# A change to a kernel

A Trainium2 kernel in raw Bass. Each change is traced through the code before it is run; then its result is given, and at the end why.

## The inputs

From the reference program:

~~~python
kernel_name = 'mk_prb_d1_jaxref_r8_a4b6ab'
~~~

The reference program's inputs, by name, type and shape:

~~~text
L0_attn_hidden_states: float32 [4, 256, 256]
L0_attn_w_qkv: float32 [256, 8192]
L0_attn_w_z: float32 [256, 4096]
L0_attn_w_b: float32 [256, 32]
L0_attn_w_a: float32 [256, 32]
L0_attn_w_out: float32 [4096, 256]
L0_attn_conv_w: float32 [8192, 4]
L0_attn_dt_bias: float32 [32]
L0_attn_A_log: float32 [32]
L0_attn_norm_weight: float32 [128]
L0_ffn_router_w: float32 [256, 8]
L0_ffn_w1: float32 [8, 256, 1024]
L0_ffn_w2: float32 [8, 512, 256]
L0_ffn_w_gate: float32 [256, 1024]
L0_ffn_w_up: float32 [256, 1024]
L0_ffn_w_down: float32 [1024, 256]
~~~

## The kernel

This version passes the check below. Parts that the changes do not touch are left out, as marked.

~~~python
from contextlib import ExitStack
import concourse.bass as bass
from concourse import mybir
F32 = mybir.dt.float32
F32R = mybir.dt.float32r
I32 = mybir.dt.int32
U32 = mybir.dt.uint32
ALU = mybir.AluOpType
ACT = mybir.ActivationFunctionType
P = 128
B, S, D = 4, 256, 256
T = B * S
NT = T // P
KD = D // P
HK, HV = 16, 32
REP = HV // HK
E, F = 8, 512
ES = 1024 // F
EA = E + ES
FJ = F // P
KS = 4
NBLK = 2 + 2 * REP
BH = B * REP
NM = BH * 2
C32, C64 = 32, 64
EC = 384
EPS_L2 = 1e-6
EPS_RMS = 1e-6
EPS_LN = 1e-5
LOG1P = 15
def at_least(eng, sem, per_group, group, count):
    value = group * per_group + count
    if isinstance(value, int) and value <= 0:
        return
    eng.wait_ge(sem, value)
def build(nc, x, w_heads, w_out, w_b, w_a, dt_bias, A_log, norm_w, router_w, w_up, w_down, out):
    n_dram = nc.dram_tensor("n_scratch", (4, REP * B * 3, C32, C32), F32).ap()
    r_dram = nc.dram_tensor("r_scratch", (4, 2 * REP * B, C32, C32), F32).ap()
    rt_dram = nc.dram_tensor("rt_scratch", (4, 2 * REP * B, C32, C32), F32).ap()
    eg_dram = nc.dram_tensor("eg_scratch", (HK, REP * B * EC), F32).ap()
    with ExitStack() as ctx:
        def sb(name, shape, dt=F32, where=ctx):
            return where.enter_context(nc.sbuf_tensor(name, shape, dt))
        def sem(name, where=ctx):
            return where.enter_context(nc.semaphore(name))
# ... lines 46 to 64 left out
        NB = 2 * T // P + E - 1
        xs_dram = nc.dram_tensor("xs_scratch", (NB * P, D), F32).ap()
        ys_dram = nc.dram_tensor("ys_scratch", (NB * P, D), F32).ap()
        with ExitStack() as c2:
# ... lines 69 to 116 left out
            pg = [c2.enter_context(nc.psum_tensor(f"pg{i}", [P, 512], F32)) for i in range(2)]
            pu = [c2.enter_context(nc.psum_tensor(f"pu{i}", [P, 512], F32)) for i in range(2)]
            pd = [c2.enter_context(nc.psum_tensor(f"pd{i}", [P, 512], F32)) for i in range(2)]
            px = [c2.enter_context(nc.psum_tensor(f"px{i}", [P, 512], F32)) for i in range(2)]
# ... lines 121 to 156 left out
            DVE_XN, ACT_STD = 2 * NT + 4, 1
            ACT_XT, ACT_XHI = ACT_STD + 4, ACT_STD + 8
            N_LO = DVE_XN + 4
            SHARED = [(s, j, half) for s in range(ES) for half in range(2) for j in range(FJ)]
            NS = len(SHARED)
            ROUTED = 16 + 2 * NT
            N_ABS, N_SP = 2, 17
            with nc.Block() as block:
# ... lines 165 to 234 left out
                    def split(s):
                        gp.wait_ge(w_hi, s + 1)
                        if s:
                            gp.wait_ge(u_full, s * NS // ES)
                        gp.tensor_tensor(w1lo[:], w1a[:, E - ES + s], w1hi[:].bitcast(F32), ALU.subtract).then_inc(w_lo, 1)
# ... lines 240 to 253 left out
                    def hi(s):
                        a.wait_ge(shared_in[s], 32)
                        if s:
                            a.wait_ge(u_full, s * NS // ES)
                        a.copy(w1hi[:], w1a[:, E - ES + s]).then_inc(w_hi, 1)
# ... lines 259 to 292 left out
                    def turned(j):
                        a.wait_ge(ht_full, j + 1)
                        if j > 1:
                            a.wait_ge(y_full, j - 1)
                        a.copy(hbT[j % 2], pd[j % 2][:]).then_inc(ht_made, 1)
# ... lines 298 to 307 left out
                    def step(ins):
                        count[0] += 1
                        ins.then_inc(route, 1)
                        v.wait_ge(route, count[0])
# ... lines 312 to 352 left out
                    def soften(ins):
                        done[0] += 1
                        ins.then_inc(decay, 1)
                        v.wait_ge(decay, done[0])
# ... lines 357 to 383 left out
                    def add(n):
                        v.wait_ge(d_full, n + 1)
                        if n == 0:
                            v.wait_ge(acc_in, 1)
                        if n >= NT // 2:
                            v.wait_ge(d_added, n - NT // 2 + 1)
                        t = 2 * n % NT
                        v.tensor_tensor(acc[:, t:t + 2, :].rearrange("p t d -> p (t d)"), pd[n % 2][:],
                                        acc[:, t:t + 2, :].rearrange("p t d -> p (t d)"), ALU.add).then_inc(d_added, 1)
# ... lines 393 to 437 left out
                    def turned(j):
                        v.wait_ge(xt_full, j + 1)
                        if j > 1:
                            v.wait_ge(u_full, NS + j - 1)
                        v.tensor_copy(xsT[j % 2][:], px[0][:, 0:D].rearrange("p (k t) -> p k t", k=KD)).then_inc(xt_made, 1)
                    def result(j):
                        v.wait_ge(y_full, j + 1)
                        if j > 1:
                            v.wait_ge(ys_out[j % 2], 16 * (j // 2))
                        v.tensor_copy(yb[j % 2], px[1][:, 0:D]).then_inc(y_made, 1)
# ... lines 448 to 465 left out
                def _(te):
# ... lines 467 to 516 left out
                    def turn_rows(j):
                        te.wait_ge(xs_in[j % NT], 16 * (j // NT + 1))
                        if j:
                            te.wait_ge(xt_made, j)
                        else:
                            te.wait_ge(decay, 1)
                        for k in range(KD):
                            ins = te.transpose(px[0][:, k * P:(k + 1) * P], xn[:, j % NT, k * P:(k + 1) * P], ident)
                        ins.then_inc(xt_full, 1)
                    def block_up(j, e):
                        te.wait_ge(xt_made, j + 1)
                        for bank, f0, made, released in ((pg, 0, g_full, silu_done), (pu, F, u_full, h_made)):
                            te.wait_ge(released, NS + j - 1)
                            for k in range(KD):
                                ins = te.matmul(bank[j % 2][:], xsT[j % 2][:, k, :],
                                                w1a[:, bass.ds(e, 1), k, f0:f0 + F].rearrange("p o f -> p (o f)"),
                                                start=(k == 0), stop=(k == KD - 1))
                            ins.then_inc(made, 1)
                    def turn_hidden(j):
                        te.wait_ge(h_made, NS + j + 1)
                        if j > 1:
                            te.wait_ge(ht_made, j - 1)
                        else:
                            te.wait_ge(d_added, NT)
                        for i in range(FJ):
                            ins = te.transpose(pd[j % 2][:, i * P:(i + 1) * P], hb[j % 2][:, i * P:(i + 1) * P], ident)
                        ins.then_inc(ht_full, 1)
                    def block_down(j, e):
                        te.wait_ge(ht_made, j + 1)
                        if j:
                            te.wait_ge(y_made, j)
                        else:
                            te.wait_ge(route, ROUTED)
                        for i in range(FJ):
                            ins = te.matmul(px[1][:, 0:D], hbT[j % 2][:, i * P:(i + 1) * P],
                                            w2a[:, bass.ds(e, 1), i, :].rearrange("p o d -> p (o d)"),
                                            start=(i == 0), stop=(i == FJ - 1))
                        ins.then_inc(y_full, 1)
# ... lines 555 to 557 left out
                    te.matmul(pR[:, 0:NT * E], earlier[:], either[:], start=True, stop=True)
                    te.matmul(pR[:, NT * E:2 * NT * E], every[:], either[:], start=True, stop=True).then_inc(counted, 1)
                    for n in range(2, 8):
                        up(n)
# ... lines 562 to 583 left out
        with ExitStack() as c3:
# ... lines 585 to 598 left out
            sqe = [sb(f"sqe{i}", [P, NT], F32, c3) for i in range(2)]
            rk2 = sb("rk2", [P, NT], F32, c3)
            wneg = sb("wneg", [P, NT, REP], F32, c3)
            ssk = sb("ssk", [P, NT], F32, c3)
            nm = [sb(f"nm{i}", [P, BH, 2, EC], F32, c3) for i in range(2)]
            halves = [sb(f"halves{i}", [P, NM * C64], F32, c3) for i in range(2)]
            rb = halves[0][C64:P].rearrange("p (i c) -> p i c", c=C32)
            prod = halves[1][C64:P, 0:256]
            rbt = halves[1][C64:P].rearrange("p (i c) -> p i c", c=C32)
            t64 = halves[1][0:C64].rearrange("p (m t) -> p m t", t=C64)
            rf = sb("rf", [P, NM, P], F32, c3)
            zz = sb("zz", [P, NM, P], F32, c3)
            p2 = zz[C64:P, :, 0:C64]
            p1 = sb("p1", [P, NM, C32], F32, c3)
            tc2 = p1
# ... lines 614 to 619 left out
            pj = [c3.enter_context(nc.psum_tensor(f"pj{i}", [P, 2, S], F32)) for i in range(2)]
            pk1 = c3.enter_context(nc.psum_tensor("pk1", [P, 2, S], F32))
            pk2 = c3.enter_context(nc.psum_tensor("pk2", [P, 2, P], F32))
            ra = [c3.enter_context(nc.psum_tensor(f"ra{i}", [P, 512], F32)) for i in range(2)]
            rv = [c3.enter_context(nc.psum_tensor(f"rv{i}", [P, 512], F32)) for i in range(2)]
# ... lines 625 to 641 left out
            r_out = sem("inverse_blocks_out", c3)
            rb_in = sem("blocks_in", c3)
            elim = sem("elimination_step", c3)
# ... lines 645 to 651 left out
            o_sq = sem("output_squared", c3)
            f_step = sem("norm_factor_step", c3)
            f_root = sem("norm_factor_root", c3)
            acc_step = sem("acc_first_head", c3)
            init = sem("heads_init", c3)
            out_sem = sem("out_written", c3)
            NELIM = 2 * (C32 - 2) + 2
            ORDER = ("Z0 SO Z1 SQ Z2 K0 Z3 K1 P4 OUT0 K2 P5 OUT1 P6 OUT2 P7 OUT3 K3 LA1 OUT4 LA2 P0 OUT5 P1 LB1_0 LB1_1 LB2_0 OUT6 "
                     "LB2_1 OUT7 P2 U1_0 U1_1 N21_0 N21_1 U2_0 U2_1 VT0 O0 P3 O1 VT1 O2 VT2 O3 VT3").split()
            ORDER_A = ("SQ Z0 Z1 E0 E1 SO Z2 Z3 P4 W P5 SK S4 E2 S5 P6 P7 E3 LA1 S6 LA2 P0 S7 LB1_0 LB1_1 LB2_0 P1 LB2_1 S0 U1_0 U1_1 "
                       "S1 U2_0 U2_1 P2 VT0 O0 P3 O1 S2 VT1 O2 VT2 O3 S3 VT3").split()
            ORDER_V = ("D0 SO D1 SQ K0 D2 K1 OUT0 P4 OUT1 D3 P5 K2 OUT2 P6 OUT3 P7 K3 OUT4 P0 OUT5 OUT6 OUT7 P1 N21_0 N21_1 P2 O0 O1 "
                       "P3 O2 O3").split()
            RING_A = {"LA1": 1, "LA2": 1, "LB1": 2, "LB2": 2, "U1": 2, "U2": 2, "VT": 4}
            RING_V = {"SQ": 1, "N21": 2, "O": 4, "SO": 1, "OUT": 8}
            def kind(item):
                return item.split("_")[0] if "_" in item else (item if item in ("LA1", "LA2", "SQ", "SK", "SO", "W") else item.rstrip("0123456789"))
            EARLY = {"W", "P0", "P1", "P2", "P3", "S0", "S1", "S2", "S3"}
            FRONT = {"P", "S", "SQ", "SK", "K", "D", "E", "VT"}
            TAIL = {"SO", "OUT"}
            VTAIL = RING_V["SO"] + RING_V["OUT"]
            AFIRST, VFIRST = RING_A["VT"], RING_V["SQ"]
            APER, VPER = sum(RING_A.values()), sum(RING_V.values())
            class Iteration:
                def __init__(self, b, odd, order, early=True, front=True, back=True, tail=True, behind=None):
                    def present(order):
                        return [i for i in order if (early if i in EARLY else front if kind(i) in FRONT else
                                                    tail if kind(i) in TAIL else back)]
# ... lines 680 to 688 left out
                    def before(i):
                        if i < 0:
                            return 0, 0
                        v = VFIRST + VPER * i - (VTAIL if i else 0) - (RING_V["SQ"] if i == NG else 0)
                        return AFIRST + APER * i, v
# ... lines 694 to 702 left out
                def p(self, item):
                    return self.pbase + self.ppos[item] + 1
                def a(self, item):
                    return self.abase + self.apos[item] + 1
                def v(self, item):
                    return self.vbase + self.vpos[item] + 1
                def a_before(self, item):
                    if isinstance(self.b, int) and self.b <= 0:
                        return AFIRST if self.b == 0 and kind(item) in FRONT else 0
                    return AFIRST + APER * (self.b - 1) + FULL_A[item] + 1
                def v_before(self, item):
                    if isinstance(self.b, int) and self.b <= 0:
                        return VFIRST if self.b == 0 and kind(item) in FRONT else 0
                    return VFIRST - VTAIL + VPER * (self.b - 1) + FULL_V[item] + 1
            FULL_A = {i: n for n, i in enumerate([i for i in ORDER if kind(i) in RING_A])}
            FULL_V = {i: n for n, i in enumerate([i for i in ORDER if kind(i) in RING_V])}
            NG = HK
            PER_PIECES = 12
# ... lines 721 to 737 left out
            def number(item):
                return int(item.split("_")[1]) if "_" in item else int(item[len(kind(item)):])
            def piece(j):
                return (j % 2, j // 2) if j < 4 else (j // 2, j % 2)
            def piece_of(it, item):
                if kind(item) == "Z":
                    return it.b, it.odd, 8 + number(item)
                j = number(item)
                return (it.b + 2, it.odd, j) if j < 4 else (it.b + 1, 1 - it.odd, j)
            def col(half_):
                return slice(half_ * 512, (half_ + 1) * 512)
            block = c3.enter_context(nc.Block())
            @block.sync
            def _(sp):
                def load_weights(n):
                    at_least(sp, head_w_hi, 1, n, 0)
                    at_least(sp, head_w_lo, 2, n, 0)
                    sp.dma_start(wraw[:], w_heads[bass.ds(n, 1)].rearrange("o p f -> p (o f)")).then_inc(head_w_in, 16)
                def load_decays(n):
                    at_least(sp, nm_made, 16, n, 0)
                    sp.dma_start(eg[:].rearrange("p r b s -> p (r b s)"),
                                 eg_dram[bass.ds(n, 1), :].rearrange("o n -> (o n)").partition_broadcast(P)).then_inc(eg_in, 16)
                def load_w_out(n, it):
                    sp.wait_ge(v_free, it.v("OUT7"))
                    sp.dma_start(wo[:], w_out[bass.ds(n, 1)].rearrange("o p r d -> p (o r) d")).then_inc(wo_in, 16)
                def blocks_out(n, par):
                    at_least(sp, nm_made, 16, n, 16)
                    for q in range(4):
                        first = C32 * q
                        cols = nm[par][first:first + C32].rearrange("p m w e -> p (m w e)").rearrange("p (k s) -> p k s", s=S)
                        sp.dma_start(n_dram[q].rearrange("k i x -> i k x"), cols[:, :, first:first + C32]
                                     ).then_inc(blocks_out_sem, 16)
                    at_least(sp, blocks_out_sem, 64, n, 64)
                    at_least(sp, r_out, 32, n, 0)
                    for c in range(2):
                        sp.dma_start(rb[2 * NM * c:2 * NM * (c + 1)],
                                     n_dram.rearrange("q (m k) i x -> k q m (i x)", k=3)[c]).then_inc(rb_in, 16)
                def blocks_back(n, it):
                    if isinstance(n, int) and n == 0:
                        sp.wait_ge(init, 3)
                    sp.wait_ge(elim, NELIM * n + NELIM - 1)
                    for c in range(2):
                        sp.dma_start(r_dram[:, c * BH:(c + 1) * BH].rearrange("q m i x -> q m (i x)"),
                                     rb[2 * NM * c:2 * NM * (c + 1)]).then_inc(r_out, 16)
                    sp.wait_ge(elim, NELIM * n + NELIM)
                    for c in range(2):
                        sp.dma_start(rt_dram[:, c * BH:(c + 1) * BH].rearrange("q m i x -> q m (i x)"),
                                     rbt[2 * NM * c:2 * NM * (c + 1)]).then_inc(rt_out, 16)
                    sp.wait_ge(r_out, 32 * n + 32)
                    at_least(sp, a_full, 1, it.a_before("U2_1"), 0)
                    for q in range(4):
                        rows = slice(C32 * q, C32 * (q + 1))
                        src = r_dram[q].rearrange("m i c -> i m c")
                        sp.dma_start(rf[rows, :, C32 * q:C32 * (q + 1)], src).then_inc(back_in, 16)
                    sp.wait_ge(rt_out, 32 * n + 32)
                    for q, tile in enumerate((t64[0:C32, :, 0:C32], t64[C32:C64, :, C32:C64], tc2[C64:C64 + C32])):
                        sp.dma_start(tile, rt_dram[q].rearrange("m i c -> i m c")).then_inc(turned_in, 16)
                load_decays(0)
                sp.dma_start(wo[:], w_out[0]).then_inc(wo_in, 16)
                def run(it):
                    b = it.b
                    if "W" in it.items:
                        load_weights(b + 2)
                    if "LA1" in it.items:
                        blocks_back(b, it)
                    if "K3" in it.items:
                        blocks_out(b + 1, 1 - it.odd)
                        if "W" in it.items:
                            load_decays(b + 2)
                    if "OUT7" in it.vpos and "O3" in it.vpos:
                        load_w_out(b, it)
                    if "OUT7" in it.vpos and "O3" not in it.vpos:
                        out_v = out.rearrange("b (h p) d -> p (b h) d", p=P)
                        for t in range(0, NT, 4):
                            sp.wait_ge(v_free, it.v(f"OUT{t + 3}"))
                            sp.dma_start(out_v[:, t:t + 4, :], acc[:, t:t + 4, :]).then_inc(out_sem, 16)
                        sp.wait_ge(out_sem, 32)
                iterations(sp, run, ORDER_A + ORDER_V)
            @block.gpsimd
            def _(gp):
                def split_lo(n, par, it):
                    gp.wait_ge(head_w_in, 16 * n + 16)
                    if "Z3" in it.ppos:
                        gp.wait_ge(pj_full, it.p("Z3"))
                    at_least(gp, conv_step, 24, n, -24)
                    at_least(gp, elim, NELIM, n, -NELIM)
                    gp.tensor_copy(taps[par][:], wraw[:, KD * NBLK * P:].rearrange("p (c k) -> p c k", k=KS)).then_inc(head_w_lo, 1)
                    gp.wait_ge(head_w_hi, n + 1)
                    gp.tensor_tensor(wlo[par][:], wraw[:, 0:KD * NBLK * P].rearrange("p (k f) -> p k f", k=KD),
                                     whi[par][:].bitcast(F32), ALU.subtract).then_inc(head_w_lo, 1)
                def eliminate(n, it):
                    gp.wait_ge(rb_in, 32 * n + 32)
                    if "W" in it.items:
                        gp.wait_ge(head_w_lo, 2 * n + 4)
                    at_least(gp, rt_out, 32, n, 0)
                    gp.memset(rb.rearrange("p i c -> p (i c)")[:, 0:C32 * C32:C32 + 1], 1.0).then_inc(elim, 1)
                    count = 1
                    for t in range(C32 - 2, 0, -1):
                        w = C32 - 1 - t
                        tmp = prod[:, 0:t * w].rearrange("p (i c) -> p i c", c=w)
                        gp.wait_ge(elim, n * NELIM + count)
                        gp.tensor_tensor(tmp, rb[:, 0:t, t:t + 1].to_broadcast([4 * NM, t, w]),
                                         rb[:, t:t + 1, t + 1:].to_broadcast([4 * NM, t, w]), ALU.mult).then_inc(elim, 1)
                        gp.wait_ge(elim, n * NELIM + count + 1)
                        gp.tensor_tensor(rb[:, 0:t, t + 1:], rb[:, 0:t, t + 1:], tmp, ALU.add).then_inc(elim, 1)
                        count += 2
                    gp.wait_ge(elim, n * NELIM + count)
                    gp.tensor_copy(rbt, rb.rearrange("p i c -> p c i")).then_inc(elim, 1)
                gp.memset(rf[:], 0.0).then_inc(init, 1)
                gp.memset(t64, 0.0).then_inc(init, 1)
                gp.wait_ge(init, 2)
                gp.memset(prod, 0.0).then_inc(init, 1)
                gp.wait_ge(init, 3)
                for i in range(2 * NT):
                    gp.indirect_dma_start(out=yg[i], out_offset=None, in_=ys_dram,
                                          in_offset=bass.IndirectOffsetOnAxis(ap=posi[:, i:i + 1], axis=0)).then_inc(gathered, 16)
                gp.wait_ge(gathered, 2 * NT * 16)
                def run(it):
                    if "W" in it.items:
                        split_lo(it.b + 2, it.odd, it)
                    if "K3" in it.items:
                        eliminate(it.b + 1, it)
                iterations(gp, run, ["W", "K3"])
            @block.scalar
            def _(a):
                def split_hi(n, par, it):
                    a.wait_ge(head_w_in, 16 * n + 16)
                    if "Z3" in it.ppos:
                        a.wait_ge(pj_full, it.p("Z3"))
                    a.copy(whi[par][:], wraw[:, 0:KD * NBLK * P].rearrange("p (k f) -> p k f", k=KD)).then_inc(head_w_hi, 1)
                def tap(it, item):
                    n, par, j = piece_of(it, item)
                    a.wait_ge(pj_full, it.p(item))
                    if j == 0:
                        a.wait_ge(head_w_lo, 2 * n + 1)
                    at_least(a, silu_made, 8, n, j - 1)
                    a.activation(conv[j % 2][:], it.pbank[item][:], ACT.Copy,
                                 scale=taps[par][:, piece(j)[0], KS - 1:KS]).then_inc(tap_made, 1)
                def silu(n, it, q):
                    a.wait_ge(conv_step, 24 * n + 3 * (q + 1))
                    if q < 4:
                        blk, half = piece(q)
                        at_least(a, kk_full, B, n, 0)
                        a.activation(kq[:, 2 * half:2 * half + 2, blk, :], conv[q % 2][:], ACT.Silu).then_inc(silu_made, 1)
                    else:
                        at_least(a, a_full, 1, it.a_before("VT3"), 0)
                        a.activation(vT[:, q // 2 - 2, col(q % 2)], conv[q % 2][:].rearrange("p b s -> p (b s)"),
                                     ACT.Silu).then_inc(silu_made, 1)
                def gate(it, item):
                    j = number(item)
                    at_least(a, v_free, 1, it.v_before("O3"), 0)
                    a.wait_ge(pj_full, it.p(item))
                    a.activation(zs[:, j // 2, col(j % 2)], it.pbank[item][:].rearrange("p b s -> p (b s)"),
                                 ACT.Silu).then_inc(z_made, 1)
                def run(it):
                    b, odd, items = it.b, it.odd, it.items
                    n, par = b + 1, 1 - odd
                    for item in items:
# ... lines 896 to 916 left out
                            a.wait_ge(small, 3 * n + 1)
                            at_least(a, a_free, 1, it.a_before("VT3"), 0)
                            a.activation(ssk[:], sk[:], ACT.Sqrt).then_inc(sk_made, 1)
                        elif item == "LA1":
                            a.wait_ge(a_full, it.a(item))
                            bank = it.abank[item]
                            a.copy(p1[C32:C64].rearrange("p m t -> p (m t)"), bank[C32:C64, :])
                            a.copy(p1[C64 + C32:P].rearrange("p m t -> p (m t)"), bank[C64 + C32:P, :]).then_inc(a_free, 1)
                        elif item == "LA2":
                            a.wait_ge(a_full, it.a(item))
                            bank = it.abank[item][:].rearrange("p (m t) -> p m t", t=C32)
                            a.copy(rf[0:C32, :, C32:C64], bank[0:C32])
                            a.copy(t64[C32:C64, :, 0:C32], bank[C32:C64])
                            a.copy(rf[C64:C64 + C32, :, C64 + C32:P], bank[C64:C64 + C32]).then_inc(a_free, 1)
                        elif k == "LB2":
                            i = number(item)
                            a.wait_ge(a_full, it.a(item))
                            a.copy(rf[0:C64, 8 * i:8 * i + 8, C64:P],
                                   it.abank[item][0:C64].rearrange("p (m t) -> p m t", t=C64)).then_inc(a_free, 1)
                        elif k == "LB1":
                            i = number(item)
                            if isinstance(b, int) and b == 0 and i == 0:
                                a.wait_ge(mixed, 2 * NT)
                            a.wait_ge(a_full, it.a(item))
                            a.copy(p2[:, 8 * i:8 * i + 8, :], it.abank[item][C64:P].rearrange("p (m t) -> p m t", t=C64)).then_inc(a_free, 1)
                        elif k in ("U1", "U2"):
                            i, c = number(item), int(k == "U2")
                            a.wait_ge(a_full, it.a(item))
                            a.copy(zz[:, c * BH + 4 * i:c * BH + 4 * i + 4, :], it.abank[item][:].rearrange("p (m t) -> p m t", t=P)).then_inc(a_free, 1)
                        elif k == "VT":
                            i = number(item)
# ... lines 948 to 950 left out
                            for r in range(REP):
                                for c in range(2):
                                    ins = a.activation(vn[:, c * BH + 2 * i + r, :], it.abank[item][:, (2 * r + c) * P:(2 * r + c + 1) * P],
                                                       ACT.Copy, scale=ssk[:, 2 * i + c:2 * i + c + 1])
                            ins.then_inc(a_free, 1)
                        elif k == "O":
                            i = number(item)
# ... lines 958 to 967 left out
            def _(v):
                def convolve(it, item):
                    n, par, j = piece_of(it, item)
                    v.wait_ge(tap_made, 8 * n + j + 1)
                    for s in range(1, KS):
                        if s > 1:
                            v.wait_ge(conv_step, 24 * n + 3 * j + s - 1)
                        y = conv[j % 2][:, :, s:S]
                        v.scalar_tensor_tensor(out=y, in0=it.pbank[item][:, :, 0:S - s],
                                               scalar=taps[par][:, piece(j)[0], KS - 1 - s:KS - s], in1=y,
                                               op0=ALU.mult, op1=ALU.add).then_inc(conv_step, 1)
                def decays(n, b_):
                    if b_ == 0:
                        v.wait_ge(eg_in, 16 * n + 16)
                    for r in range(REP):
                        decay = eg[:, r, b_, 0:S]
                        v.tensor_tensor_scan(decay, decay, start[:, 0:S], 0.0, ALU.mult, ALU.add).then_inc(decay_made, 1)
                def key_scales(n, it, par):
                    bank = it.vbank["SQ"]
                    v.wait_ge(v_full, it.v("SQ"))
# ... lines 988 to 991 left out
                    v.tensor_scalar(sqe[par][:].rearrange("p (b c) -> p b c", c=2), sums[:, :, 1, :], EPS_L2, EPS_RMS * P,
                                    ALU.add, ALU.mult).then_inc(v_free, 1)
                    v.wait_ge(small, 3 * n + 1)
                    v.reciprocal(rk2[:], sk[:]).then_inc(small, 1)
                    v.wait_ge(small, 3 * n + 2)
                    v.scalar_tensor_tensor(out=wneg[:], in0=beta[:, bass.ds(n, 1), :, :].rearrange("p o t r -> p (o t) r"),
                                           scalar=-1.0, in1=rk2[:].unsqueeze(2).to_broadcast([P, NT, REP]),
                                           op0=ALU.mult, op1=ALU.mult).then_inc(small, 1)
                def decayed(n, par, b_):
                    if b_ == 0:
                        v.wait_ge(small, 3 * n + 3)
                    v.wait_ge(kk_full, B * n + b_ + 1)
                    v.wait_ge(cross_made, 2 * B * n + 2 * b_ + 2)
                    for c, bank, lo, hi, at in ((0, pk1, 0, S, P), (1, pk2, S, EC, 0)):
                        w = hi - lo
                        for r in range(REP):
                            bh = b_ * REP + r
                            v.scalar_tensor_tensor(out=nm[par][:, bh, :, lo:hi], in0=bank[:], scalar=wneg[:, 2 * b_ + c, r:r + 1],
                                                   in1=eg[:, r, b_, at:at + w].unsqueeze(1).to_broadcast([P, 2, w]),
                                                   op0=ALU.mult, op1=ALU.mult).then_inc(nm_made, 1)
                def combine():
                    v.wait_ge(gathered, 2 * NT * 16)
                    for i in range(2 * NT):
                        t = i % NT
                        if i >= NT:
                            v.wait_ge(mixed, i - NT + 1)
                        v.scalar_tensor_tensor(out=acc[:, t, :], in0=yg[i], scalar=s12[:, i // NT, t:t + 1],
                                               in1=acc[:, t, :], op0=ALU.mult, op1=ALU.add).then_inc(mixed, 1)
                    v.wait_ge(mixed, 2 * NT)
                def run(it):
                    b, odd, items = it.b, it.odd, it.items
                    n, par = b + 1, 1 - odd
                    if not isinstance(b, int) or b >= 0:
                        v.wait_ge(v_free, it.vbase)
                    for item in items:
                        k = kind(item)
                        if item == "P0" and isinstance(b, int) and b == -1:
                            combine()
                        if k == "P":
                            convolve(it, item)
                        elif item == "SQ":
                            key_scales(n, it, par)
                        elif k == "D":
                            decays(n, number(item))
                        elif k == "K":
                            decayed(n, par, number(item))
                        elif k == "N21":
                            i = number(item)
                            v.wait_ge(v_full, it.v(item))
                            part = vn[:, BH + 4 * i:BH + 4 * i + 4, :]
                            v.tensor_tensor(part, it.vbank[item][:].rearrange("p (m t) -> p m t", t=P), part, ALU.add).then_inc(v_free, 1)
                        elif k == "O":
                            i = number(item)
                            if i == 0:
                                v.wait_ge(z_made, 4 * b + 4)
                                if "OUT7" in it.vpos:
                                    v.wait_ge(v_full, it.v("OUT7"))
                            v.wait_ge(o_sq, 4 * b + i + 1)
                            v.scalar_tensor_tensor(out=gated[:, :, i * S:(i + 1) * S],
                                                   in0=it.vbank[item][:].rearrange("p (r s) -> p r s", r=2),
                                                   scalar=nwneg[:, 0:1], in1=zs[:, :, i * S:(i + 1) * S],
                                                   op0=ALU.mult, op1=ALU.mult).then_inc(v_free, 1)
                        elif item == "SO":
                            v.wait_ge(v_full, it.v(item))
                            v.transpose(osum, it.vbank[item][:].rearrange("p (t x) -> p t x", x=C32)).then_inc(o_turned, 1)
                            v.wait_ge(o_turned, b)
                            for r in range(REP):
                                ins = v.scalar_tensor_tensor(out=f2[:, :, r].rearrange("p (i c) -> p i c", c=2),
                                                             in0=osum[:, :, 0].rearrange("p (i r c) -> p i r c", r=REP, c=2)[:, :, r, :],
                                                             scalar=1.0 / P, in1=sqe[par][:].rearrange("p (i c) -> p i c", c=2),
                                                             op0=ALU.mult, op1=ALU.add)
                            ins.then_inc(v_free, 1)
                        elif k == "OUT":
                            t = number(item)
                            if t == 0:
                                v.wait_ge(f_root, b)
                                v.reciprocal(fr[:], fr[:]).then_inc(f_step, 1)
                                v.wait_ge(f_step, b)
                            v.wait_ge(v_full, it.v(item))
                            bank = it.vbank[item]
                            v.scalar_tensor_tensor(out=acc[:, t, :], in0=bank[:, 0:D], scalar=fr[:, t, 0:1], in1=acc[:, t, :],
                                                   op0=ALU.mult, op1=ALU.add).then_inc(acc_step, 1)
                            v.wait_ge(acc_step, NT * (b - 1) + t + 1)
                            v.scalar_tensor_tensor(out=acc[:, t, :], in0=bank[:, D:2 * D], scalar=fr[:, t, 1:2], in1=acc[:, t, :],
                                                   op0=ALU.mult, op1=ALU.add).then_inc(v_free, 1)
                iterations(v, run, ORDER_V)
            @block.tensor
            def _(te):
                def emptied(it, item):
                    n, par, j = piece_of(it, item)
                    if j >= 8:
                        te.wait_ge(z_made, 4 * n + j - 7)
                    else:
                        te.wait_ge(conv_step, 24 * n + 3 * (j + 1))
# ... lines 1086 to 1100 left out
                def fill_a(it, item, after=None):
                    place = it.apos[item] - 1 if after is None else max(it.apos[item] - 1, it.apos[after] + 1)
                    at_least(te, a_free, 1, it.abase, place)
                    return it.abank[item]
                def fill_v(it, item, after=None):
                    place = it.vpos[item] - 1 if after is None else max(it.vpos[item] - 1, it.vpos[after] + 1)
                    at_least(te, v_free, 1, it.vbase, place)
                    return it.vbank[item]
                def across(par, m, first, size):
                    at = S * (m // BH) + first + size
                    return nm[par][first:first + size, m % BH, 0, at:at + size]
                def run(it):
# ... lines 1113 to 1115 left out
                    for item in items:
# ... lines 1117 to 1127 left out
                        elif k == "K":
# ... lines 1129 to 1133 left out
                            at_least(te, nm_made, 16, n, 4 * i)
                            te.matmul(pk2[:], kq[:, i, 0, P:S], kq[:, i, :, P:S], start=True, stop=True).then_inc(kk_full, 1)
                        elif k == "VT":
                            i = number(item)
# ... lines 1138 to 1142 left out
                                                       vT[:, r, (2 * i + c) * P:(2 * i + c + 1) * P], ident)
                            ins.then_inc(a_full, 1)
                        elif item == "LA1":
                            if isinstance(b, int) and b == 0:
                                te.wait_ge(init, 3)
                            te.wait_ge(nm_made, 16 * b + 16)
                            te.wait_ge(turned_in, 48 * b + 48)
                            bank = fill_a(it, item)
                            for m in range(NM):
                                c = slice(m * C32, (m + 1) * C32)
                                te.matmul(bank[C32:C64, c], across(odd, m, 0, C32), t64[0:C32, m, 0:C32], start=True, stop=True,
                                          tile_position=(0, C32))
                                ins = te.matmul(bank[C64 + C32:P, c], across(odd, m, C64, C32), tc2[C64:C64 + C32, m, :],
                                                start=True, stop=True, tile_position=(C64, C64 + C32))
                            ins.then_inc(a_full, 1)
                        elif item == "LA2":
                            te.wait_ge(back_in, 64 * b + 64)
                            bank = fill_a(it, item, "LA1")
                            for m in range(NM):
                                c = slice(m * C32, (m + 1) * C32)
                                te.matmul(bank[0:C32, c], p1[C32:C64, m, :], rf[C32:C64, m, C32:C64], start=True, stop=True,
                                          tile_position=(C32, 0))
                                te.matmul(bank[C32:C64, c], rf[C32:C64, m, C32:C64], p1[C32:C64, m, :], start=True, stop=True,
# ... lines 1166 to 1192 left out
                        elif k == "N21":
                            i = number(item)
                            te.wait_ge(a_free, it.a(f"U1_{i}"))
                            bank = fill_v(it, item)
                            for q in range(4):
# ... lines 1198 to 1200 left out
                        elif k == "O":
                            i = number(item)
                            te.wait_ge(a_free, it.a("U2_1"))
                            bank = fill_v(it, item)
                            for r in range(REP):
# ... lines 1206 to 1227 left out
def kernel(L0_attn_hidden_states, L0_attn_w_qkv, L0_attn_w_z, L0_attn_w_b, L0_attn_w_a, L0_attn_w_out, L0_attn_conv_w,
# ... lines 1229 to 1232 left out
    from concourse.bass_utils import run_bass_kernel_spmd
    def blocks(w, first, count):
        w = np.asarray(w)[:, first * P:(first + HK * count) * P]
        return w.reshape(KD, P, HK, count, P).transpose(2, 1, 0, 3, 4)
    def conv_blocks(w, first, count):
        return np.asarray(w)[first * P:(first + HK * count) * P].reshape(HK, count, P, KS).transpose(0, 2, 1, 3)
    wqkv, cw = L0_attn_w_qkv, L0_attn_conv_w
# ... lines 1240 to 1256 left out
    args = {name: nc.dram_tensor(name, a.shape, mybir.dt.from_np(a.dtype), kind="ExternalInput").ap()
            for name, a in arrays.items()}
    out = nc.dram_tensor("out", (B, S, D), F32, kind="ExternalOutput").ap()
# ... lines 1260 to 1263 left out
~~~

## The check

Each version is built for the chip and then run in the instruction-level simulator with its race detector on. The run must end, and the outputs must be finite and agree with the reference within bounds. A version can fail by a data race, a semaphore race, a deadlock, NaN or inf, wrong values, a read of memory that it has not written, or a refusal by the build. The simulator fills memory that was never written with NaN and refuses most reads of bytes that still belong to an earlier tile. The race detector takes semaphore waits and drains, with what follows from them, as order. Queue order serves between TensorE's matmuls and transposes, except in the row-tile case below; on another engine it does not order a compute instruction's write after an earlier compute instruction's read, whatever the distance. It also counts as data races, when nothing orders them, two engines on one PSUM bank and 32-partition quadrant, reads included; two matmuls from different row tiles of one tiling mode into one bank and quadrant; and two Pool instructions in which different Q7 cores both read or both write the same 16 partitions, the cores being counted from each operand's start partition. A wait on an engine's compute instruction covers its earlier compute instructions. Most reads of SBUF or PSUM bytes last written under another tensor's name are refused, padding included.

## Change 1, to the kernel above

~~~diff
--- before.py
+++ after.py
@@ -34,9 +34,9 @@
         return
     eng.wait_ge(sem, value)
 def build(nc, x, w_heads, w_out, w_b, w_a, dt_bias, A_log, norm_w, router_w, w_up, w_down, out):
-    n_dram = nc.dram_tensor("n_scratch", (4, REP * B * 3, C32, C32), F32).ap()
-    r_dram = nc.dram_tensor("r_scratch", (4, 2 * REP * B, C32, C32), F32).ap()
-    rt_dram = nc.dram_tensor("rt_scratch", (4, 2 * REP * B, C32, C32), F32).ap()
+    n_dram = nc.dram_tensor("n_scratch", (4, 2, REP * B, C32, C32), F32).ap()
+    r_dram = nc.dram_tensor("r_scratch", (2, 4, 2 * REP * B, C32 // 2, C32), F32).ap()
+    rt_dram = nc.dram_tensor("rt_scratch", (2, 4, 2 * REP * B, C32, C32 // 2), F32).ap()
     eg_dram = nc.dram_tensor("eg_scratch", (HK, REP * B * EC), F32).ap()
     with ExitStack() as ctx:
         def sb(name, shape, dt=F32, where=ctx):
@@ -602,9 +602,12 @@
             ssk = sb("ssk", [P, NT], F32, c3)
             nm = [sb(f"nm{i}", [P, BH, 2, EC], F32, c3) for i in range(2)]
             halves = [sb(f"halves{i}", [P, NM * C64], F32, c3) for i in range(2)]
-            rb = halves[0][C64:P].rearrange("p (i c) -> p i c", c=C32)
-            prod = halves[1][C64:P, 0:256]
-            rbt = halves[1][C64:P].rearrange("p (i c) -> p i c", c=C32)
+            HR = C32 // 2
+            rows = sb("rows", [P, HR * C32 + 136], F32, c3)
+            nb = halves[0][:].rearrange("p (i c) -> p i c", c=C32)
+            rbt = halves[0][:, 0:C32 * HR].rearrange("p (c i) -> p c i", i=HR)
+            rb = rows[:, 0:HR * C32].rearrange("p (i c) -> p i c", c=C32)
+            prod = rows[:, HR * C32:]
             t64 = halves[1][0:C64].rearrange("p (m t) -> p m t", t=C64)
             rf = sb("rf", [P, NM, P], F32, c3)
             zz = sb("zz", [P, NM, P], F32, c3)
@@ -655,7 +658,7 @@
             acc_step = sem("acc_first_head", c3)
             init = sem("heads_init", c3)
             out_sem = sem("out_written", c3)
-            NELIM = 2 * (C32 - 2) + 2
+            NELIM = 2 * (C32 - 1) + 4
             ORDER = ("Z0 SO Z1 SQ Z2 K0 Z3 K1 P4 OUT0 K2 P5 OUT1 P6 OUT2 P7 OUT3 K3 LA1 OUT4 LA2 P0 OUT5 P1 LB1_0 LB1_1 LB2_0 OUT6 "
                      "LB2_1 OUT7 P2 U1_0 U1_1 N21_0 N21_1 U2_0 U2_1 VT0 O0 P3 O1 VT1 O2 VT2 O3 VT3").split()
             ORDER_A = ("SQ Z0 Z1 E0 E1 SO Z2 Z3 P4 W P5 SK S4 E2 S5 P6 P7 E3 LA1 S6 LA2 P0 S7 LB1_0 LB1_1 LB2_0 P1 LB2_1 S0 U1_0 U1_1 "
@@ -764,34 +767,33 @@
                     at_least(sp, nm_made, 16, n, 16)
                     for q in range(4):
                         first = C32 * q
-                        cols = nm[par][first:first + C32].rearrange("p m w e -> p (m w e)").rearrange("p (k s) -> p k s", s=S)
-                        sp.dma_start(n_dram[q].rearrange("k i x -> i k x"), cols[:, :, first:first + C32]
-                                     ).then_inc(blocks_out_sem, 16)
-                    at_least(sp, blocks_out_sem, 64, n, 64)
-                    at_least(sp, r_out, 32, n, 0)
-                    for c in range(2):
-                        sp.dma_start(rb[2 * NM * c:2 * NM * (c + 1)],
-                                     n_dram.rearrange("q (m k) i x -> k q m (i x)", k=3)[c]).then_inc(rb_in, 16)
+                        cols = nm[par][first:first + C32].rearrange("p m w e -> p (m w e)").rearrange("p (m k s) -> p k m s", k=3, s=S)
+                        for k in range(2):
+                            sp.dma_start(n_dram[q, k].rearrange("m i x -> i m x"), cols[:, k, :, first:first + C32]
+                                         ).then_inc(blocks_out_sem, 16)
+                    at_least(sp, blocks_out_sem, 128, n, 128)
+                    at_least(sp, rt_out, 16, n, 0)
+                    for h in range(2):
+                        sp.dma_start(halves[0][C64 * h:C64 * (h + 1)],
+                                     n_dram.rearrange("q k m i x -> (q k m) (i x)")).then_inc(rb_in, 16)
                 def blocks_back(n, it):
                     if isinstance(n, int) and n == 0:
                         sp.wait_ge(init, 3)
                     sp.wait_ge(elim, NELIM * n + NELIM - 1)
-                    for c in range(2):
-                        sp.dma_start(r_dram[:, c * BH:(c + 1) * BH].rearrange("q m i x -> q m (i x)"),
-                                     rb[2 * NM * c:2 * NM * (c + 1)]).then_inc(r_out, 16)
+                    sp.dma_start(r_dram.rearrange("h q m i x -> (h q m) (i x)"), rows[:, 0:HR * C32]).then_inc(r_out, 16)
                     sp.wait_ge(elim, NELIM * n + NELIM)
-                    for c in range(2):
-                        sp.dma_start(rt_dram[:, c * BH:(c + 1) * BH].rearrange("q m i x -> q m (i x)"),
-                                     rbt[2 * NM * c:2 * NM * (c + 1)]).then_inc(rt_out, 16)
-                    sp.wait_ge(r_out, 32 * n + 32)
+                    sp.dma_start(rt_dram.rearrange("h q m c i -> (h q m) (c i)"), halves[0][:, 0:C32 * HR]).then_inc(rt_out, 16)
+                    sp.wait_ge(rt_out, 16 * n + 16)
                     at_least(sp, a_full, 1, it.a_before("U2_1"), 0)
+                    for q, tile, step in ((0, t64[0:C32], C32), (1, t64[C32:C64, :, HR:], C32), (2, tc2[C64:C64 + C32], HR)):
+                        for h in range(2):
+                            sp.dma_start(tile[:, :, h * step:h * step + HR], rt_dram[h, q].rearrange("m c i -> c m i")
+                                         ).then_inc(turned_in, 16)
+                    sp.wait_ge(r_out, 16 * n + 16)
                     for q in range(4):
-                        rows = slice(C32 * q, C32 * (q + 1))
-                        src = r_dram[q].rearrange("m i c -> i m c")
-                        sp.dma_start(rf[rows, :, C32 * q:C32 * (q + 1)], src).then_inc(back_in, 16)
-                    sp.wait_ge(rt_out, 32 * n + 32)
-                    for q, tile in enumerate((t64[0:C32, :, 0:C32], t64[C32:C64, :, C32:C64], tc2[C64:C64 + C32])):
-                        sp.dma_start(tile, rt_dram[q].rearrange("m i c -> i m c")).then_inc(turned_in, 16)
+                        for h in range(2):
+                            sp.dma_start(rf[C32 * q + h:C32 * (q + 1):2, :, C32 * q:C32 * (q + 1)],
+                                         r_dram[h, q].rearrange("m i x -> i m x")).then_inc(back_in, 16)
                 load_decays(0)
                 sp.dma_start(wo[:], w_out[0]).then_inc(wo_in, 16)
                 def run(it):
@@ -826,22 +828,26 @@
                     gp.tensor_tensor(wlo[par][:], wraw[:, 0:KD * NBLK * P].rearrange("p (k f) -> p k f", k=KD),
                                      whi[par][:].bitcast(F32), ALU.subtract).then_inc(head_w_lo, 1)
                 def eliminate(n, it):
-                    gp.wait_ge(rb_in, 32 * n + 32)
                     if "W" in it.items:
                         gp.wait_ge(head_w_lo, 2 * n + 4)
-                    at_least(gp, rt_out, 32, n, 0)
-                    gp.memset(rb.rearrange("p i c -> p (i c)")[:, 0:C32 * C32:C32 + 1], 1.0).then_inc(elim, 1)
-                    count = 1
-                    for t in range(C32 - 2, 0, -1):
-                        w = C32 - 1 - t
-                        tmp = prod[:, 0:t * w].rearrange("p (i c) -> p i c", c=w)
-                        gp.wait_ge(elim, n * NELIM + count)
-                        gp.tensor_tensor(tmp, rb[:, 0:t, t:t + 1].to_broadcast([4 * NM, t, w]),
-                                         rb[:, t:t + 1, t + 1:].to_broadcast([4 * NM, t, w]), ALU.mult).then_inc(elim, 1)
-                        gp.wait_ge(elim, n * NELIM + count + 1)
-                        gp.tensor_tensor(rb[:, 0:t, t + 1:], rb[:, 0:t, t + 1:], tmp, ALU.add).then_inc(elim, 1)
+                    at_least(gp, r_out, 16, n, 0)
+                    first = n * NELIM
+                    gp.memset(rows[:, 0:HR * C32], 0.0).then_inc(elim, 1)
+                    gp.wait_ge(elim, first + 1)
+                    for h in range(2):
+                        gp.memset(rows[C64 * h:C64 * (h + 1), h:HR * C32:C32 + 2], 1.0).then_inc(elim, 1)
+                    count = 3
+                    gp.wait_ge(rb_in, 32 * n + 32)
+                    for t in range(C32 - 1):
+                        w, r = C32 - 1 - t, t // 2 + 1
+                        tmp = prod[:, 0:r * w].rearrange("p (i c) -> p i c", c=w)
+                        gp.wait_ge(elim, first + count)
+                        gp.tensor_tensor(tmp, rb[:, 0:r, t:t + 1].to_broadcast([P, r, w]),
+                                         nb[:, t:t + 1, t + 1:].to_broadcast([P, r, w]), ALU.mult).then_inc(elim, 1)
+                        gp.wait_ge(elim, first + count + 1)
+                        gp.tensor_tensor(rb[:, 0:r, t + 1:], rb[:, 0:r, t + 1:], tmp, ALU.add).then_inc(elim, 1)
                         count += 2
-                    gp.wait_ge(elim, n * NELIM + count)
+                    gp.wait_ge(elim, first + count)
                     gp.tensor_copy(rbt, rb.rearrange("p i c -> p c i")).then_inc(elim, 1)
                 gp.memset(rf[:], 0.0).then_inc(init, 1)
                 gp.memset(t64, 0.0).then_inc(init, 1)
@@ -920,13 +926,16 @@
                         elif item == "LA1":
                             a.wait_ge(a_full, it.a(item))
                             bank = it.abank[item]
-                            a.copy(p1[C32:C64].rearrange("p m t -> p (m t)"), bank[C32:C64, :])
-                            a.copy(p1[C64 + C32:P].rearrange("p m t -> p (m t)"), bank[C64 + C32:P, :]).then_inc(a_free, 1)
+                            for end in (C64, P):
+                                ins = a.copy(p1[end - C32:end].rearrange("p m (i h) -> p m h i", h=2),
+                                             bank[end - C32:end].rearrange("p (m h i) -> p m h i", h=2, i=HR))
+                            ins.then_inc(a_free, 1)
                         elif item == "LA2":
                             a.wait_ge(a_full, it.a(item))
                             bank = it.abank[item][:].rearrange("p (m t) -> p m t", t=C32)
                             a.copy(rf[0:C32, :, C32:C64], bank[0:C32])
-                            a.copy(t64[C32:C64, :, 0:C32], bank[C32:C64])
+                            a.copy(t64[C32:C64].rearrange("p m (h j) -> p m h j", h=2)[:, :, :, 0:HR],
+                                   bank[C32:C64].rearrange("p m (i h) -> p m h i", h=2))
                             a.copy(rf[C64:C64 + C32, :, C64 + C32:P], bank[C64:C64 + C32]).then_inc(a_free, 1)
                         elif k == "LB2":
                             i = number(item)
@@ -938,7 +947,8 @@
                             if isinstance(b, int) and b == 0 and i == 0:
                                 a.wait_ge(mixed, 2 * NT)
                             a.wait_ge(a_full, it.a(item))
-                            a.copy(p2[:, 8 * i:8 * i + 8, :], it.abank[item][C64:P].rearrange("p (m t) -> p m t", t=C64)).then_inc(a_free, 1)
+                            a.copy(p2[:, 8 * i:8 * i + 8, :].rearrange("p m (j h) -> p m h j", h=2),
+                                   it.abank[item][C64:P].rearrange("p (m h j) -> p m h j", h=2, j=C32)).then_inc(a_free, 1)
                         elif k in ("U1", "U2"):
                             i, c = number(item), int(k == "U2")
                             a.wait_ge(a_full, it.a(item))
@@ -1146,17 +1156,18 @@
                             if isinstance(b, int) and b == 0:
                                 te.wait_ge(init, 3)
                             te.wait_ge(nm_made, 16 * b + 16)
-                            te.wait_ge(turned_in, 48 * b + 48)
+                            te.wait_ge(turned_in, 96 * b + 96)
                             bank = fill_a(it, item)
+                            first_t = t64[0:C32].rearrange("p m (h j) -> p m h j", h=2)[:, :, :, 0:HR]
                             for m in range(NM):
                                 c = slice(m * C32, (m + 1) * C32)
-                                te.matmul(bank[C32:C64, c], across(odd, m, 0, C32), t64[0:C32, m, 0:C32], start=True, stop=True,
+                                te.matmul(bank[C32:C64, c], across(odd, m, 0, C32), first_t[:, m], start=True, stop=True,
                                           tile_position=(0, C32))
                                 ins = te.matmul(bank[C64 + C32:P, c], across(odd, m, C64, C32), tc2[C64:C64 + C32, m, :],
                                                 start=True, stop=True, tile_position=(C64, C64 + C32))
                             ins.then_inc(a_full, 1)
                         elif item == "LA2":
-                            te.wait_ge(back_in, 64 * b + 64)
+                            te.wait_ge(back_in, 128 * b + 128)
                             bank = fill_a(it, item, "LA1")
                             for m in range(NM):
                                 c = slice(m * C32, (m + 1) * C32)
~~~

### Trace

1. Hunks in order.
- `n_dram` becomes (4,2,8,32,32); `r_dram` becomes (2,4,16,16,32); `rt_dram` becomes (2,4,16,32,16).
- New SBUF tensor `rows` [128, 648]. `nb` and `rbt` alias `halves[0]`; `rb` and `prod` alias `rows`.
- `NELIM` goes from 62 to 66.
- `blocks_out`: eight DMAs (`blocks_out_sem` 128 per head), a wait on `rt_out` 16n, and two loads of all of `halves[0]`.
- `blocks_back`: one `r_out` and one `rt_out` DMA per head, six `turned_in` and eight `back_in` DMAs.
- `eliminate`: an `r_out` wait replaces the `rt_out` wait, `rb_in` is waited later, and a forward elimination on `rows` replaces the old one.
- ScalarE LA1, LA2 and LB1 copies permute columns. TensorE LA1 waits 96b+96 and reads `first_t`; LA2 waits 128b+128.

2. Does `n_dram` keep the right blocks? Per partition `nm` holds 8·2·384 = 6144 floats = 8·3·256. `cols[:, k, :, first:first + C32]` is [32,8,32]. For k=0, m=0 it starts at flat `first`; for k=1 at 256+first, and 256+96+32 = 384. That matches `at = S * (m // BH) + first + size` in `across`, less one block. The load puts q·16+k·8+m on a partition, 64 in all, twice. Row k·8+m is the old index c·BH+m, so the mapping holds.

3. Is the elimination right? Partition half h holds actual rows 2i+h. The diagonal sits at 32i+2i+h = 34i+h, and `h:HR * C32:C32 + 2` gives i=0..15, the last being 510 or 511 of 512. The loop computes R[:, t+1:] += R[:, t]·N[t, t+1:] for t=0..30, which builds R = I + R·N, the same inverse as the descending form. At t=0, r=1 and w=31. At t=14, r=8 and w=17, product 136, exactly the width of `prod`; t=16 gives 135 and t=12 gives 133. At t=30, r=16 and w=1. For h=1 and even t the extra row t+1 has a zero in column t, so it adds zero.

4. Counts: 1 + 2 + 62 + 1 = 66 = `NELIM`. SP's wait for NELIM−1 = 65 is met when the final add is done, before the copy into `rbt`. Its wait for 66 is met by that copy. `rb_in` is 32 per head, `turned_in` 96, `back_in` 128, and `r_out` and `rt_out` 16 each; every wait agrees.

5. Do the permuted columns come back to natural order? `rt_dram[h, q]` lands in `t64` at 32h+0..15 for q=0 and 32h+16..31 for q=1, and in `tc2` at 16h. LA1's product has (h i) columns, and ScalarE writes them through `(i h)`. LA2's lower-left product has natural columns and is written to 32h+0..15. In LB1, column 32h+j maps to 2j+h: j<16 covers 0..31 and j≥16 covers 32..63. The zeros of `t64` rows 0..31 at 32h+16..31 come from the init memset. `rf[C32*q+h : ... : 2]` restores natural rows in a DMA, whose leading dimension steps whole rows. These close.

6. Is `first_t[:, m]` a legal moving operand? It is [32,2,16], 32 elements with a free-dimension stride, against a flat 32-column output. Sizes agree. The printed lines do not show whether the builder requires equal rank, so that question adds no finding.

7. Who may still use `halves[0]` when it is reloaded? The load of head n follows `at_least(sp, rt_out, 16, n, 0)`, so the read of `rbt` for n−1 has landed. That DMA was itself issued after elim 66n, so all Pool reads of `nb` are done. Whether lines 614 to 619 name `halves[0][0:C64]` is not visible.

8. Space: `rows` adds 2592 bytes per partition. The total cannot be formed from the printed lines.

9. Who orders the new first write of `rows`? It is `gp.memset(rows[:, 0:HR * C32], 0.0)`. For head n−1 the last Pool instruction was `gp.tensor_copy(rbt, rb.rearrange(...))`, which reads these same bytes. SP's DMA reads them too. The DMA is covered by `at_least(gp, r_out, 16, n, 0)`. Is the copy covered?
- SP issues that DMA after elim 66(n−1)+65, the final add, not the copy. So reaching `r_out` 16n says nothing about the copy.
- The old form waited on `rb_in` 32n+32 and on `rt_out` 32n before its first write. Both implied the copy's completion. The first has moved below the memsets; the second is gone.

10. Does another wait cover it in the usual trip? With "W" present, `split_lo(b + 2)` runs first with `at_least(gp, elim, NELIM, n, -NELIM)`, that is 66(b+1). For b=0 this is elim ≥ 66, the copy of head 0, before `eliminate(1)`. For b=6 it is 462, the copy of head 6. For b=13 it is 924, the copy of head 13. These trips close.

11. The last elimination is head 15, at b=14. "W" there would mean loading head b+2 = 16, but `w_heads` has HK = 16 heads, 0..15. `iterations` is left out, but `if "W" in it.items` inside `eliminate` shows that a trip with K3 and without W exists. In it `split_lo` is skipped and so is the `head_w_lo` wait. What remains before the memset is `r_out` ≥ 240, met by head 14's DMA, issued after elim 66·14+65 = 989. The copy's increment is the 990th, and nothing on Pool waits for 990 before the memset. `gp.wait_ge(elim, first + 1)`, that is 991, comes after it.

12. Does Pool order itself here? Both operands start at partition 0, so the same core serves the same partitions. The stated check, however, gives no order on this engine to a write after an earlier read without a wait. The Trainium skill's GPSIMD reference likewise says that completion gates only what waits on the semaphore and does not hold back the next Pool instruction. The read of `rb` by head 14's copy and the zeroing for head 15 therefore stand unordered.

13. Remaining places. The two diagonal memsets cover disjoint partitions; the one starting at partition 64 follows the full memset through elim first+1. The first multiply waits for first+3. `tmp` reuse is ordered by the elim waits on each add. The `t64` and `rf` writes follow `a_before("U2_1")`.

14. Forecast: arithmetic, counts and layout hold on the printed lines. The fault met is the unordered pair on `rows` in the last elimination, independent of timing for a detector that follows waits. Unseen builder rules and an unseen barrier in `iterations` are the doubts. A data race is expected.

Verdict before the run: it fails with a data race (chance of passing: 20 in 100).

### Result

The version failed with a data race.

~~~text
RaceCondition: Single-core race (core 0)
WRITE(rows) without proper synchronization with prior op READ(rows) which is Pool instruction #1075, but this WRITE is only synchronized with Pool instructions through #1074.
Prior Instruction I-5969 :  PL TensorCopy wait:S[elimination_step]>=989 out=[dt.float32@halves0_set:[[1024, 128], [1, 512]]] in=[dt.float32@rows_set:[[648, 128], [1, 32], [32, 16]]]  update:S[elimination_step]++1
Current Instruction I-5971 :  PL Memset wait:S[inverse_blocks_out]>=240 out=[dt.float32@rows_set:[[648, 128], [1, 512]]] mode=Const constant=0  update:S[elimination_step]++1
~~~

## Trying a fix

Steps 9 to 11 found this. Pool TensorCopy I-5969, waiting for elim 989, is head 14's `rbt` copy; Memset I-5971, waiting for `r_out` 240, opens head 15. The memset needs the copy's own increment, 990.

~~~diff
--- before.py
+++ after.py
@@ -832,4 +832,5 @@
                         gp.wait_ge(head_w_lo, 2 * n + 4)
                     at_least(gp, r_out, 16, n, 0)
+                    at_least(gp, elim, NELIM, n, 0)
                     first = n * NELIM
                     gp.memset(rows[:, 0:HR * C32], 0.0).then_inc(elim, 1)
~~~

The added wait asks for 66n before the first write of `rows`, so 990 for head 15, which is the copy's increment. Only earlier Pool instructions supply it, so it cannot block, and for head 0 `at_least` returns at once. No count or space changes. The later uses of `rows` already wait on `elim`. The remaining risk is a second fault behind this one in the last head's product or copies, or a wrong value from the permuted columns. Chance of passing: 84 in 100.

The patched version passed the check.

The run confirms that the wait for 66n closes the reported pair and that nothing behind it trips the check; it was not run on a chip. The patch cures the fault the check names and keeps the whole change. It gives up only the chance for the zeroing to start before the previous head's copy has completed. In trips with "W" it repeats an order that `split_lo` already gives. Moving the `rb_in` wait back above the memsets would be another mend by the printed lines, since the load behind it is issued after `rt_out` 16n, which follows the copy; it was not tried, and it would also hold the zeroing back until that load has landed.

## Why change 1 failed

The deciding rule is the check's: on Pool, queue order does not order a write after an earlier read, whatever the distance, so a wait or a drain has to cover the reader, either on its own semaphore or through a later event that follows from its completion. Before the change, `rb_in` 32n+32 and `rt_out` 32n stood ahead of the first write, and both followed the copy. In trips with "W", `split_lo` still covers it; the reported trip most likely lacks "W".

On a chip both operands start at partition 0, so each Q7 core reads and zeroes its own partitions. The GPSIMD page says a core starts instruction N+1 once it finishes its share of N, and the TensorE page calls GPSIMD strict FIFO per Q7. By those statements only the checker objects; not run.

The trace in hindsight. The forecast was right, by the right cause; steps 9 to 11 decided it. One inference in step 12 is false: the sentence it takes from the Trainium skill is there, but it does not leave this pair without order. The warning concerns partitions a different core wrote, and it lets a core start the next instruction only after finishing its own share, which orders this same-core pair. Step 11 inferred a trip without "W" although `iterations` is left out; the reported write fits that. Step 6 left the rank of `first_t[:, m]` open and step 14 the builder's rules; the patched version passes with those lines, which settles both for the build. The message also settles that no unseen barrier in `iterations` orders the pair.

To carry over. When a routine's first write moves ahead of a wait, or a wait is replaced by another semaphore, check for every trip, including the last where optional work drops out, that the remaining waits cover the previous trip's final reader on each engine and not merely the instruction before it.
